# A change to a kernel

A Trainium2 kernel in Tile for eight cores. Each change is traced through the code before it is run; then its result is given, and at the end why.

## The inputs

From the reference program:

~~~python
kernel_name = 'mk_seq_postln_d1_jaxref_r8_846206'
~~~

The reference program's inputs, by name, type and shape, before any split over the cores:

~~~text
L0_attn_X: bfloat16 [2, 1024, 256]
L0_attn_ln_g: bfloat16 [256]
L0_attn_ln_b: bfloat16 [256]
L0_attn_Wq: bfloat16 [256, 256]
L0_attn_bq: bfloat16 [256]
L0_attn_Wk: bfloat16 [256, 256]
L0_attn_bk: bfloat16 [256]
L0_attn_Wv: bfloat16 [256, 256]
L0_attn_bv: bfloat16 [256]
L0_attn_Wo: bfloat16 [256, 256]
L0_attn_bo: bfloat16 [256]
L0_ffn_U: bfloat16 [8, 256, 64]
L0_ffn_V: bfloat16 [8, 64, 256]
L0_ffn_W1: bfloat16 [256, 256]
L0_ffn_b1: bfloat16 [256]
L0_ffn_W2: bfloat16 [256, 8]
L0_ffn_b2: bfloat16 [8]
~~~

## The kernel

This version passes the check below.

~~~python
import concourse.bass as bass
import concourse.tile as tile
from concourse import mybir
F32 = mybir.dt.float32
BF16 = mybir.dt.bfloat16
I32 = mybir.dt.int32
ALU = mybir.AluOpType
ACTF = mybir.ActivationFunctionType
AX = mybir.AxisListType
SHIFT = 28.0
FB_ENGINES = (mybir.EngineType.PE, mybir.EngineType.DVE, mybir.EngineType.Activation, mybir.EngineType.Pool, mybir.EngineType.SP)
NEG = -1.0e30
SUM_MIN, SUM_MAX = 1.0e-30, 1.0e30
ALL_OK = 0x47000000
def input_shard_spec():
    return {"L0_attn_X": ("core_a", None, None)}
def kernel(tc, ins, outs):
    nc = tc.nc
    X = ins["L0_attn_X"]
    out = outs[0]
    with tc.sbuf_pool(name="cst", bufs=1) as cst, tc.sbuf_pool(name="wk", bufs=2) as wk, \
            tc.sbuf_pool(name="pp", bufs=4) as pp, \
            tc.psum_pool(name="ps_s", bufs=2) as ps_s, tc.psum_pool(name="ps_m", bufs=2) as ps_m, \
            tc.psum_pool(name="ps_a", bufs=2) as ps_a, \
            tc.manual_schedule(engines={mybir.EngineType.PE, mybir.EngineType.Pool, mybir.EngineType.DVE, mybir.EngineType.Activation}):
        def T(shape, dt, name):
            return cst.tile(shape, dt, name=name)
        x2 = X[0, :, :]
        xT = [T([128, 2, 512], BF16, "xT%d" % n) for n in range(2)]
        xr = [T([128, 4, 256], BF16, "xr%d" % n) for n in range(2)]
        xo = T([128, 2, 1, 256], BF16, "xo")
        wq = T([128, 2, 256], BF16, "wq")
        wkk = T([128, 2, 256], BF16, "wkk")
        wv = T([128, 2, 256], BF16, "wv")
        wo = T([128, 2, 256], BF16, "wo")
        w1 = T([128, 2, 256], BF16, "w1")
        w2 = T([128, 2, 8], BF16, "w2")
        u_sb = T([128, 2, 8, 64], BF16, "u_sb")
        vT = T([128, 2, 512], BF16, "vT")
        g = T([128, 2], BF16, "g")
        b = T([128, 2], BF16, "b")
        bq = T([128, 2], BF16, "bq")
        bv = T([128, 2], BF16, "bv")
        b1 = T([128, 2], BF16, "b1")
        bo = T([1, 256], BF16, "bo")
        b2 = T([1, 8], BF16, "b2")
        def wap(n):
            return ins[n].rearrange("(t p) e -> p t e", p=128)
        def vap(n):
            return ins[n].rearrange("(t p) -> p t", p=128)
        def xr_load(n):
            nc.scalar.dma_start(out=xr[n][:], in_=x2[512 * n:512 * (n + 1), :].rearrange("(t p) d -> p t d", p=128))
        nc.gpsimd.dma_start(out=g[:], in_=vap("L0_attn_ln_g"))
        xr_load(0)
        nc.sync.dma_start(out=wkk[:], in_=wap("L0_attn_Wk"))
        nc.sync.dma_start_transpose(out=xT[0][:], in_=x2[0:512, :])
        nc.scalar.dma_start(out=wq[:], in_=wap("L0_attn_Wq"))
        nc.scalar.dma_start(out=wv[:], in_=wap("L0_attn_Wv"))
        nc.scalar.preload_act_table_set("natural_log_exp_and_others")
        onesb = T([128, 128], BF16, "onesb")
        ident = T([128, 128], BF16, "ident")
        cen = T([128, 2, 128], BF16, "cen")
        negt = T([128, 132], BF16, "negt")
        Lw = T([128, 132], BF16, "Lw")
        L = T([128, 128], BF16, "L")
        pidx = T([128, 1], I32, "pidx")
        m_eo = T([128, 2], F32, "m_eo")
        eps = T([128, 1], F32, "eps")
        ones48 = T([128, 48], BF16, "ones48")
        vp = T([128, 8, 8, 48], BF16, "vp")
        gf = T([128, 2], F32, "gf")
        gd = T([128, 2], BF16, "gd")
        gq = T([128, 2, 256], BF16, "gq")
        gv = T([128, 2, 256], BF16, "gv")
        nc.vector.memset(onesb[:], 1.0)
        nc.vector.memset(cen[:, 1, :], -1.0 / 256)
        nc.vector.memset(eps[:], 1e-5)
        nc.vector.memset(ones48[:], 1.0)
        nc.vector.memset(ones48[:, 16:32], 0.0)
        nc.gpsimd.iota(pidx[:], pattern=[[0, 1]], base=0, channel_multiplier=1)
        nc.gpsimd.affine_select(out=ident[:], in_=onesb[:], pattern=[[-1, 128]], compare_op=ALU.is_equal,
                                fill=0.0, base=0, channel_multiplier=1)
        nc.gpsimd.dma_start(out=b[:], in_=vap("L0_attn_ln_b"))
        nc.gpsimd.dma_start(out=bq[:], in_=vap("L0_attn_bq"))
        nc.gpsimd.tensor_scalar(out=cen[:, 0, :], in0=ident[:], scalar1=-1.0 / 256, scalar2=None, op0=ALU.add)
        nc.gpsimd.memset(negt[:], NEG)
        for r in range(4):
            nc.gpsimd.affine_select(out=Lw[32 * r:32 * r + 32, :], in_=negt[32 * r:32 * r + 32, :], pattern=[[1, 132]],
                                    compare_op=ALU.is_gt, fill=0.0, base=-3, channel_multiplier=-4)
        nc.gpsimd.memset(vp[:, 0:4, :, 16:32], 0.0)
        nc.gpsimd.dma_start(out=bv[:], in_=vap("L0_attn_bv"))
        nc.gpsimd.dma_start(out=b1[:], in_=vap("L0_ffn_b1"))
        nc.gpsimd.memset(vp[:, 4:8, :, 16:32], 0.0)
        nc.gpsimd.dma_start(out=bo[:], in_=ins["L0_attn_bo"][:].unsqueeze(0))
        nc.gpsimd.dma_start(out=w2[:], in_=wap("L0_ffn_W2"))
        nc.gpsimd.dma_start(out=b2[:], in_=ins["L0_ffn_b2"][:].unsqueeze(0))
        Mw = T([128, 516], F32, "Mw")
        nc.gpsimd.memset(Mw[:], NEG)
        nc.gpsimd.affine_select(out=Mw[:], in_=Mw[:], pattern=[[1, 516]], compare_op=ALU.is_gt, fill=0.0, base=-3, channel_multiplier=-4)
        b1f = T([128, 2], F32, "b1f")
        nc.gpsimd.tensor_copy(out=b1f[:], in_=b1[:])
        xr_load(1)
        nc.sync.dma_start_transpose(out=xT[1][:], in_=x2[512:1024, :])
        nc.sync.dma_start(out=wo[:], in_=wap("L0_attn_Wo"))
        pid_sp = nc.sync.partition_id()
        c_sp = pid_sp % 4
        nc.sync.dma_start(
            out=xo[:],
            in_=x2.rearrange("(h p c) d -> p h c d", h=2, c=4)[:, :, bass.ds(c_sp, 1), :],
        )
        for t in range(2):
            nc.sync.dma_start(out=u_sb[:, t, :, :], in_=ins["L0_ffn_U"].rearrange("k (t p) r -> t p k r", p=128)[t])
        nc.sync.dma_start(out=w1[:], in_=wap("L0_ffn_W1"))
        nc.sync.dma_start_transpose(out=vT[:], in_=ins["L0_ffn_V"].rearrange("k r d -> (k r) d"))
        st = T([128, 8, 6], F32, "st")
        mv = T([128, 8, 2], F32, "mv")
        rk = T([128, 8], F32, "rk")
        rhi = T([128, 8], BF16, "rhi")
        rlo = T([128, 8], BF16, "rlo")
        lnv = T([128, 8], F32, "lnv")
        def stats_dve(ts):
            for t in ts:
                nc.vector.bn_stats(out=st[:, t, :], in_=xr[t // 4][:, t % 4, :])
            for t in ts:
                nc.vector.bn_aggr(out=mv[:, t, :], in_=st[:, t, :])
        def stats_act(n):
            s = slice(4 * n, 4 * n + 4)
            nc.scalar.activation(out=lnv[:, s], in_=mv[:, s, 1], func=ACTF.Ln, bias=eps[:, 0:1])
            nc.scalar.activation(out=rk[:, s], in_=lnv[:, s], func=ACTF.Exp, scale=-0.5)
        def split(n):
            s = slice(4 * n, 4 * n + 4)
            nc.vector.tensor_copy(out=rhi[:, s], in_=rk[:, s])
            nc.vector.tensor_tensor(out=rlo[:, s], in0=rk[:, s], in1=rhi[:, s], op=ALU.subtract)
        def stile():
            return ps_s.tile([128, 2, 512], F32, name="s")
        def mtile(shape, dt=F32):
            return ps_m.tile(shape, dt, name="m")
        def atile():
            return ps_a.tile([128, 512], F32, name="acc")
        ck = T([128, 2, 256], BF16, "ck")
        cq = T([128, 2, 256], BF16, "cq")
        cv = T([128, 2, 256], BF16, "cv")
        kT = T([128, 2, 1024], BF16, "kT")
        qm = T([128, 2, 2, 256], BF16, "qm")
        cqv = T([128, 2], F32, "cqv")
        pbv = T([128, 2], F32, "pbv")
        cvb = T([128, 2], BF16, "cvb")
        def rB(n, p):
            for i in range(2):
                for t in range(4):
                    nc.tensor.matmul(p[:, 128 * t:128 * (t + 1)],
                                     lhsT=(rhi, rlo)[i][:, 4 * n + t:4 * n + t + 1].broadcast_to([128, 128]), rhs=ident[:],
                                     start=i == 0 and t == 0, stop=i == 1, skip_group_check=True)
        def kmm(n, T_, dst):
            for kt in range(2):
                nc.tensor.matmul(dst, lhsT=ck[:, kt, 128 * T_:128 * (T_ + 1)], rhs=xT[n][:, kt, :], start=kt == 0, stop=kt == 1)
        def qmm(h, T_, dst):
            for kt in range(2):
                nc.tensor.matmul(dst, lhsT=cq[:, kt, 128 * T_:128 * (T_ + 1)],
                                 rhs=xT[h][:, kt, :].rearrange("p (i c) -> p c i", c=4)[:, bass.ds(c_pe, 1), :],
                                 start=kt == 0, stop=kt == 1)
        def vmm(t, dst):
            for kt in range(2):
                nc.tensor.matmul(dst, lhsT=xT[t // 4][:, kt, 128 * (t % 4):128 * (t % 4 + 1)], rhs=cv[:, kt, :],
                                 start=kt == 0, stop=kt == 1)
        def vevac(t, src, eng):
            dst = vp[:, t, :, :].rearrange("p a (e x) -> p a e x", x=16)[:, :, 0:3:2, :]
            src = src.rearrange("p (a e d) -> p a e d", e=2, d=16)
            if eng is nc.scalar:
                nc.scalar.mul(out=dst, in_=src, mul=rk[:, t:t + 1])
            else:
                eng.tensor_scalar(out=dst, in0=src, scalar1=rk[:, t:t + 1], scalar2=None, op0=ALU.mult)
        def qevac(h, q, rbs):
            qt = wk.tile([128, 2, 128], F32, name="qt")
            qb = wk.tile([128, 2, 128], BF16, name="qb")
            rown = rbs.rearrange("p (i c) -> p c i", c=4)[:, bass.ds(c_dve, 1), :]
            nc.vector.tensor_tensor(out=qt[:], in0=q, in1=rown.broadcast_to([128, 2, 128]), op=ALU.mult)
            nc.vector.tensor_scalar(out=qb[:, 0, :], in0=qt[:, 0, :], scalar1=cqv[:, 0:1], scalar2=None, op0=ALU.add)
            if True:
                nc.vector.tensor_scalar(out=qb[:, 1, :], in0=qt[:, 1, :], scalar1=cqv[:, 1:2], scalar2=None, op0=ALU.add)
            for e in range(2):
                nc.vector.tensor_scalar(out=qm[:, :, e, 128 * h:128 * (h + 1)], in0=qb[:], scalar1=m_eo[:, e:e + 1],
                                        scalar2=None, op0=ALU.mult)
        def dummy(dst, n, width=512):
            for _ in range(n):
                nc.tensor.matmul(dst[:, 0:width], lhsT=onesb[:], rhs=onesb[:, 0:1].broadcast_to([128, width]), start=True, stop=True)
        if True:
            sA, sB = stile(), stile()
            dummy(sA[:, 1, :], 10)
            pid_pe = nc.tensor.partition_id()
            c_pe = pid_pe % 4
            pid_dve = nc.vector.partition_id()
            c_dve = pid_dve % 4
            nc.vector.tensor_scalar(out=pidx[:], in0=pidx[:], scalar1=16, scalar2=None, op0=ALU.bitwise_and)
            nc.vector.tensor_scalar(out=m_eo[:, 0:1], in0=pidx[:], scalar1=0.0, scalar2=None, op0=ALU.is_equal)
            nc.vector.tensor_scalar(out=m_eo[:, 1:2], in0=pidx[:], scalar1=0.0, scalar2=None, op0=ALU.is_gt)
            nc.vector.tensor_copy(out=gf[:], in_=g[:])
            nc.vector.tensor_scalar(out=gd[:], in0=g[:], scalar1=1.0 / 256, scalar2=None, op0=ALU.mult)
            pc_k = atile()
            for kt in range(2):
                nc.tensor.matmul(pc_k[:, 0:256], lhsT=gd[:, kt:kt + 1].broadcast_to([128, 128]), rhs=wkk[:, kt, :],
                                 start=kt == 0, stop=kt == 1)
            dummy(sA[:, 1, :], 3)
            stats_dve(range(4))
            stats_act(0)
            def gam(dst, src):
                for t in range(2):
                    nc.vector.tensor_scalar(out=dst[:, t, :], in0=src[:, t, :], scalar1=gf[:, t:t + 1], scalar2=None, op0=ALU.mult)
            def center(dst, src, ps):
                pc = ps.rearrange("p (m e) -> p m e", m=2)
                for mt in range(2):
                    for kt in range(2):
                        nc.tensor.matmul(pc[:, mt, :], lhsT=cen[:, 0 if mt == kt else 1, :], rhs=src[:, kt, :],
                                         start=kt == 0, stop=kt == 1)
                nc.scalar.copy(out=dst[:], in_=pc)
            gam(gq, wq)
            for t in range(2):
                nc.vector.scalar_tensor_tensor(out=ck[:, t, :], in0=wkk[:, t, :], scalar=gf[:, t:t + 1], in1=pc_k[:, 0:256],
                                               op0=ALU.mult, op1=ALU.subtract)
            center(cq, gq, sA[:, 0, :])
            split(0)
            gam(gv, wv)
            kmm(0, 0, sB[:, 0, :])
            rb0, rbs0 = atile(), T([128, 512], F32, "rbs0")
            rB(0, rb0)
            nc.scalar.copy(out=rbs0[:], in_=rb0[:])
            pcv = mtile([128, 512])
            center(cv, gv, pcv[:])
            pb = mtile([128, 4])
            for i, w in enumerate((wq, wv)):
                for T_ in range(2):
                    for kt in range(2):
                        nc.tensor.matmul(pb[:, 2 * i + T_:2 * i + T_ + 1], lhsT=w[:, kt, 128 * T_:128 * (T_ + 1)], rhs=b[:, kt:kt + 1],
                                         start=kt == 0, stop=kt == 1)
            pq0 = atile()
            pq0v = pq0[:, 0:256].rearrange("p (t i) -> p t i", t=2)
            for T_ in range(2):
                qmm(0, T_, pq0v[:, T_:T_ + 1, :])
            nc.vector.tensor_copy(out=L[:].unsqueeze(1), in_=Lw[:, bass.ds(3 - c_dve, 128)].unsqueeze(1))
            nc.vector.tensor_tensor(out=cqv[:], in0=pb[:, 0:2], in1=bq[:], op=ALU.add)
            nc.vector.tensor_copy(out=pbv[:], in_=pb[:, 2:4])
            nc.vector.tensor_tensor(out=kT[:, 0, 0:512], in0=sB[:, 0, :], in1=rbs0[:], op=ALU.mult)
            qevac(0, pq0v, rbs0[:])
            pv = [mtile([128, 2, 256]), None]
            for j in range(2):
                vmm(j, pv[0][:, j, :])
            kt1 = mtile([128, 512])
            kmm(0, 1, kt1[:])
            pv[1] = atile()[:].rearrange("p (a b) -> p a b", a=2)
            for j in range(2):
                vmm(2 + j, pv[1][:, j, :])
            for t in range(2):
                vevac(t, pv[0][:, t, :], nc.scalar)
            for t in range(2):
                vevac(2 + t, pv[1][:, t, :], nc.vector)
            nc.vector.tensor_tensor(out=kT[:, 1, 0:512], in0=kt1[:], in1=rbs0[:], op=ALU.mult)
            stats_dve(range(4, 8))
        uT = T([128, 4, 256], BF16, "uT")
        rbs1 = T([128, 512], F32, "rbs1")
        pq1 = []
        def f_qmm1():
            pq1.append(mtile([128, 2, 128]))
            for T_ in range(2):
                qmm(1, T_, pq1[0][:, T_:T_ + 1, :])
        def f_rb1():
            split(1)
            nc.vector.tensor_tensor(out=cvb[:], in0=pbv[:], in1=bv[:], op=ALU.add)
            p = mtile([128, 512])
            rB(1, p)
            nc.vector.tensor_copy(out=rbs1[:], in_=p[:])
            qevac(1, pq1[0][:], rbs1[:])
        def f_k1(T_):
            def f():
                pk = mtile([128, 512])
                kmm(1, T_, pk[:])
                nc.vector.tensor_tensor(out=kT[:, T_, 512:1024], in0=pk[:], in1=rbs1[:], op=ALU.mult)
            return f
        def f_v1(tt):
            def f():
                pv = mtile([128, 2, 256])
                for j in range(2):
                    vmm(2 * tt + j, pv[:, j, :])
                for j in range(2):
                    vevac(2 * tt + j, pv[:, j, :], nc.vector)
            return f
        def f_u(jj):
            def f():
                pu = mtile([128, 2, 256], BF16)
                for j in range(2):
                    for dt in range(2):
                        nc.tensor.transpose(pu[:, j, 128 * dt:128 * (dt + 1)],
                                            u_sb[:, dt, 4 * jj + 2 * j:4 * jj + 2 * j + 2, :].rearrange("p k r -> p (k r)"), ident[:])
                nc.vector.tensor_copy(out=uT[:, 2 * jj:2 * jj + 2, :], in_=pu[:])
            return f
        yo = [T([128, 256], BF16, "y0"), T([128, 256], BF16, "y1")]
        avs = [T([128, 2, 128], BF16, "av%d" % h) for h in range(2)]
        recs = [T([128, 2, 128], F32, "rec%d" % h) for h in range(2)]
        pairs = []
        order = [(0, T_, e, 0) for T_ in range(2) for e in range(2)]
        order += [(1, T_, e, c) for c in range(2) for T_ in range(2) for e in range(2)]
        for h, T_, e, c in order:
            segs, off = [], 0
            for t in range(4 * c, 4 * c + 4):
                c0 = 32 * (t - 4 * h) if t // 4 == h else 0
                segs.append((t, c0, 128 - c0, off))
                off += 128 - c0
            pairs.append((h, T_, e, segs, off, e == 0 and c == 0, e == 1 and c == h))
        S_t, P_t, acc_t = {}, {}, {}
        def emit_S(k, rp):
            h, T_, e, segs, width, first, last = pairs[k]
            if rp == 0:
                P_t[k] = pp.tile([128, 4, 512], BF16, name="P")
            S = stile()
            if k > 0 and rp == 0:
                dummy(S[:, 0, :], 1, 256 if width == 512 else 160)
                if k in (3, 4):
                    dummy(S[:, 0, :], 2)
            for (t, c0, w, off) in segs:
                diag = t // 4 == h
                for rr in range(2):
                    r = 2 * rp + rr
                    nc.tensor.matmul(S[:, rr, off:off + w], lhsT=kT[32 * r:32 * r + 32, T_, 128 * t:128 * (t + 1)],
                                     rhs=qm[32 * r:32 * r + 32, T_, e, 128 * h + c0:128 * h + c0 + w],
                                     start=True, stop=not diag, skip_group_check=True)
                if diag:
                    for rr in range(2):
                        r = 2 * rp + rr
                        nc.tensor.matmul(S[:, rr, off:off + 32], lhsT=L[32 * r:32 * r + 32, :],
                                         rhs=ident[32 * r:32 * r + 32, 32 * r:32 * r + 32], start=False, stop=True,
                                         skip_group_check=True)
            nc.scalar.activation(out=P_t[k][:, 2 * rp:2 * rp + 2, 0:width], in_=S[:, :, 0:width], func=ACTF.Exp,
                                 scale=0.25, bias=-SHIFT)
        def emit_PV(k):
            h, T_, e, segs, width, first, last = pairs[k]
            if first:
                acc_t[h, T_] = atile()
            acc = acc_t[h, T_]
            P = P_t[k]
            for (t, c0, w, off) in segs:
                for o in range(2):
                    for r in range(4):
                        lhsT = vp[:, t, 4 * T_ + r, 16 * e:16 * e + 32] if o == 0 else ones48[:, 16 * e:16 * e + 32]
                        nc.tensor.matmul(acc[32 * r:32 * r + 32, 128 * o + c0:128 * o + c0 + w], lhsT=lhsT, rhs=P[:, r, off:off + w],
                                         start=first and t == 0 and o == 0, stop=True, skip_group_check=True,
                                         tile_position=(0, 32 * r))
        def fin(h, T_):
            def f():
                acc = acc_t[h, T_]
                nc.vector.reciprocal(out=recs[h][:, T_, :], in_=acc[:, 128:256])
                nc.vector.tensor_tensor(out=avs[h][:, T_, :], in0=acc[:, 0:128], in1=recs[h][:, T_, :], op=ALU.mult)
            return f
        def ln(src, dst, nm, bias):
            s6 = wk.tile([128, 6], F32, name=nm + "s")
            m2 = wk.tile([128, 2], F32, name=nm + "m")
            l = wk.tile([128, 1], F32, name=nm + "l")
            r = wk.tile([128, 1], F32, name=nm + "r")
            nc.vector.bn_stats(out=s6[:], in_=src)
            nc.vector.bn_aggr(out=m2[:], in_=s6[:])
            nc.scalar.activation(out=l[:], in_=m2[:, 1:2], func=ACTF.Ln, bias=bias)
            nc.scalar.activation(out=r[:], in_=l[:], func=ACTF.Exp, scale=-0.5)
            nc.vector.tensor_scalar(out=dst, in0=src, scalar1=m2[:, 0:1], scalar2=r[:, 0:1],
                                    op0=ALU.subtract, op1=ALU.mult)
        shares = {}
        def tail(h, share=None):
            def pm(big=False):
                if h == 1 and big:
                    return stile()[:, 0, :]
                return mtile([128, 512])[:]
            po = pm(True)[:, 0:256]
            x1 = wk.tile([128, 256], BF16, name="x1")
            x1T = wk.tile([128, 2, 128], BF16, name="x1T")
            hT = wk.tile([128, 2, 128], BF16, name="hT")
            nm = wk.tile([128, 1], F32, name="nm")
            ex = wk.tile([128, 8], BF16, name="ex")
            es = wk.tile([128, 1], F32, name="es")
            vxs = wk.tile([128, 512], F32, name="vxs")
            if share is None:
                share = (wk.tile([128, 1], F32, name="ee"), wk.tile([128, 256], BF16, name="x1e"),
                         wk.tile([128, 4, 128], BF16, name="vx"))
            ee, x1e, vx = share
            shares[h] = share
            def s0():
                nc.tensor.matmul(po, lhsT=ident[:], rhs=xo[:, h, 0, :], start=True, stop=False)
                for T_ in range(2):
                    nc.tensor.matmul(po, lhsT=cvb[:, T_:T_ + 1].broadcast_to([128, 128]), rhs=wo[:, T_, :], start=False, stop=False)
                nc.tensor.matmul(po, lhsT=onesb[0:1, :], rhs=bo[:], start=False, stop=False)
            def s1():
                for T_ in range(2):
                    nc.tensor.matmul(po, lhsT=avs[h][:, T_, :], rhs=wo[:, T_, :], start=False, stop=T_ == 1)
                ln(po, x1[:], "l1", eps[:, 0:1])
            def s2():
                pt = mtile([128, 2, 128], BF16)
                for dt in range(2):
                    nc.tensor.transpose(pt[:, dt, :], x1[:, 128 * dt:128 * (dt + 1)], ident[:])
                nc.vector.tensor_copy(out=x1T[:], in_=pt[:])
            def s3():
                ph = [pm(True)[:, 0:128], pm()[:, 0:128]]
                for mt in range(2):
                    for kt in range(2):
                        nc.tensor.matmul(ph[mt], lhsT=w1[:, kt, 128 * mt:128 * (mt + 1)], rhs=x1T[:, kt, :],
                                         start=kt == 0, stop=kt == 1)
                    if h == 1 and mt == 1:
                        nc.scalar.activation(out=hT[:, mt, :], in_=ph[mt], func=ACTF.Relu, bias=b1f[:, mt:mt + 1])
                    else:
                        nc.vector.tensor_scalar(out=hT[:, mt, :], in0=ph[mt], scalar1=b1f[:, mt:mt + 1], scalar2=0.0,
                                                op0=ALU.add, op1=ALU.max)
            def s4():
                pl = mtile([128, 8])
                nc.tensor.matmul(pl[:], lhsT=onesb[0:1, :], rhs=b2[:], start=True, stop=False)
                for mt in range(2):
                    nc.tensor.matmul(pl[:], lhsT=hT[:, mt, :], rhs=w2[:, mt, :], start=False, stop=mt == 1)
                pvx = pm(True)
                for j in range(4):
                    for kt in range(2):
                        nc.tensor.matmul(pvx[:, 128 * j:128 * (j + 1)], lhsT=vT[:, kt, 128 * j:128 * (j + 1)], rhs=x1T[:, kt, :],
                                         start=kt == 0, stop=kt == 1)
                nc.vector.tensor_reduce(out=nm[:], in_=pl[:], axis=AX.X, op=ALU.max, negate=True)
                nc.scalar.activation(out=ex[:], in_=pl[:], func=ACTF.Exp, bias=nm[:])
                if h == 0:
                    nc.vector.tensor_copy(out=vxs[:], in_=pvx)
                else:
                    nc.scalar.copy(out=vxs[:], in_=pvx)
                nc.vector.tensor_reduce(out=es[:], in_=ex[:], axis=AX.X, op=ALU.add)
                nc.vector.tensor_scalar(out=x1e[:], in0=x1[:], scalar1=es[:], scalar2=None, op0=ALU.mult)
                nc.vector.scalar_tensor_tensor(out=ee[:], in0=es[:], scalar=1e-5, in1=es[:], op0=ALU.mult, op1=ALU.mult)
            peb = []
            def s5():
                p = mtile([128, 512])
                peb.append(p)
                for k in range(8):
                    nc.tensor.matmul(p[64 * (k % 2):64 * (k % 2) + 64, 128 * (k // 2):128 * (k // 2 + 1)],
                                     lhsT=ex[:, k:k + 1].broadcast_to([128, 64]),
                                     rhs=ident[:], start=True, stop=True, skip_group_check=True)
                for jj in range(2):
                    nc.vector.tensor_tensor(out=vx[:, 2 * jj:2 * jj + 2, :].rearrange("p a b -> p (a b)"),
                                            in0=p[:, 256 * jj:256 * (jj + 1)], in1=vxs[:, 256 * jj:256 * (jj + 1)], op=ALU.mult)
            def s6():
                pf = pm(True)[:, 0:256]
                nc.tensor.matmul(pf, lhsT=ident[:], rhs=x1e[:], start=True, stop=False)
                for j in range(4):
                    nc.tensor.matmul(pf, lhsT=vx[:, j, :], rhs=uT[:, j, :], start=False, stop=j == 3)
                ln(pf, yo[h][:], "l2", ee[:, 0:1])
            return [s0, s1, s2, s3, s4, s5, s6]
        ok = [T([128, 2, 128], BF16, "ok%d" % h) for h in range(2)]
        okn = [T([1, 1], F32, "okn%d" % h) for h in range(2)]
        flag = {}
        def guard(h, T_):
            def f():
                a = wk.tile([128, 128], F32, name="ga")
                c = wk.tile([128, 128], F32, name="gc")
                rec = recs[h][:, T_, :]
                nc.gpsimd.tensor_scalar(out=a[:], in0=rec, scalar1=1.0 / SUM_MAX, scalar2=None, op0=ALU.is_ge)
                nc.gpsimd.tensor_scalar(out=c[:], in0=rec, scalar1=1.0 / SUM_MIN, scalar2=None, op0=ALU.is_le)
                nc.gpsimd.tensor_tensor(out=ok[h][:, T_, :], in0=a[:], in1=c[:], op=ALU.mult)
            return f
        def guard_sum(h):
            def f():
                p = mtile([1, 256])
                nc.tensor.matmul(p[:], lhsT=onesb[:, 0:1], rhs=ok[h][:].rearrange("p a b -> p (a b)"), start=True, stop=True)
                nc.vector.tensor_reduce(out=okn[h][:], in_=p[:], axis=AX.X, op=ALU.add)
                flag[h] = nc.values_load(okn[h][:].bitcast(I32), engines=FB_ENGINES, min_val=0, max_val=ALL_OK,
                                         skip_runtime_bounds_check_because="the count of a 0/1 tile lies in its bounds")
            return f
        xnm, xsm, xP, xPT = T([128, 1], F32, "xnm"), T([128, 1], F32, "xsm"), T([128, 2, 512], BF16, "xP"), T([128, 4, 128], BF16, "xPT")
        xq, xV = T([128, 4, 128], BF16, "xq"), T([128, 8, 176], BF16, "xV")
        xS, mk = T([128, 2, 512], F32, "xS"), T([128, 512], F32, "mk")
        qflat = qm[:].rearrange("p t e i -> p (t e) i")
        vflat = vp[:].rearrange("p t a x -> p t (a x)")
        def exact(h):
            n = 512 * (h + 1)
            xSf, xPf = xS[:].rearrange("p a b -> p (a b)")[:, 0:n], xP[:].rearrange("p a b -> p (a b)")[:, 0:n]
            nc.vector.tensor_copy(out=mk[:].unsqueeze(1), in_=Mw[:, bass.ds(3 - c_dve, 512)].unsqueeze(1))
            nc.vector.memset(avs[h][:], 0.0)
            nc.vector.memset(xq[:], 0.0)
            with tc.For_i(0, 4, 1) as i:
                T_ = i // 2
                acc = atile()
                for r in range(4):
                    R = slice(32 * r, 32 * r + 32)
                    nc.vector.tensor_copy(out=xq[R, r:r + 1, :], in_=qflat[R, bass.ds(i, 1), 128 * h:128 * h + 128])
                nc.vector.tensor_copy(out=xV[:, 0:4 * h + 4, :], in_=vflat[:, 0:4 * h + 4, bass.ds(192 * T_ + 16 * (i % 2), 176)])
                for r in range(4):
                    R = slice(32 * r, 32 * r + 32)
                    for c in range(h + 1):
                        S = mtile([128, 512])
                        nc.tensor.matmul(S[:].unsqueeze(1), lhsT=xq[:, r, :], rhs=kT[:, bass.ds(T_, 1), 512 * c:512 * c + 512],
                                         start=True, stop=True)
                        if c == h:
                            nc.vector.tensor_tensor(out=xS[:, c, :], in0=S[:], in1=mk[:], op=ALU.add)
                        else:
                            nc.vector.tensor_copy(out=xS[:, c, :], in_=S[:])
                    nc.vector.tensor_reduce(out=xnm[:], in_=xSf, axis=AX.X, op=ALU.max, negate=True)
                    nc.vector.tensor_scalar(out=xnm[:], in0=xnm[:], scalar1=0.25, scalar2=None, op0=ALU.mult)
                    nc.scalar.activation(out=xPf, in_=xSf, func=ACTF.Exp, scale=0.25, bias=xnm[:])
                    nc.vector.tensor_reduce(out=xsm[:], in_=xPf, axis=AX.X, op=ALU.add)
                    nc.vector.reciprocal(out=xsm[:], in_=xsm[:])
                    nc.vector.tensor_scalar(out=xPf, in0=xPf, scalar1=xsm[:], scalar2=None, op0=ALU.mult)
                    for c in range(h + 1):
                        pt = mtile([128, 4, 128], BF16)
                        for j in range(4):
                            nc.tensor.transpose(pt[:, j, :], xP[:, c, 128 * j:128 * (j + 1)], ident[:])
                        nc.vector.tensor_copy(out=xPT[:], in_=pt[:])
                        for j in range(4):
                            nc.tensor.matmul(acc[R, 0:128], lhsT=xV[:, 4 * c + j, 48 * r:48 * r + 32],
                                             rhs=xPT[:, j, :], start=c == 0 and j == 0, stop=c == h and j == 3,
                                             skip_group_check=True, tile_position=(0, 32 * r))
                av = avs[h][:, bass.ds(T_, 1), :]
                nc.vector.tensor_tensor(out=av, in0=acc[:, 0:128].unsqueeze(1), in1=av, op=ALU.add)
        tails = {}
        def start_tail(h, n):
            def f():
                tails[h] = tail(h)
                for i in range(n):
                    tails[h][i]()
            return f
        def st_(h, i):
            return lambda: tails[h][i]()
        def f_dummy(n, width=512):
            def f():
                d = mtile([128, 512])
                dummy(d, n, width)
            return f
        def fallback(h, n):
            with tc.If(flag[h] < ALL_OK, preferred_fallthrough_block=False):
                exact(h)
                ts = tail(h, shares[h])
                for i in range(n):
                    ts[i]()
        pre = {1: [lambda: stats_act(1)]}
        fill = {0: [f_qmm1], 1: [f_rb1], 3: [fin(0, 0), fin(0, 1), guard(0, 0), guard(0, 1), f_k1(0)],
                4: [start_tail(0, 2), f_k1(1)], 5: [f_v1(2), st_(0, 2)], 6: [f_u(0), st_(0, 3), f_v1(3)],
                7: [f_u(1), st_(0, 4)], 8: [st_(0, 5)], 9: [fin(1, 0), guard(1, 0), st_(0, 6), guard_sum(0)],
                11: [fin(1, 1), guard(1, 1)]}
        N = len(pairs)
        emit_S(0, 0)
        emit_S(0, 1)
        for k in range(N):
            for f in pre.get(k, []):
                f()
            if k + 1 < N:
                emit_S(k + 1, 0)
                emit_S(k + 1, 1)
            else:
                fallback(0, 7)
                start_tail(1, 1)()
            emit_PV(k)
            for f in fill.get(k, []):
                f()
        tails[1][1]()
        tails[1][2]()
        tails[1][3]()
        guard_sum(1)()
        tails[1][4]()
        tails[1][5]()
        fallback(1, 6)
        tails[1][6]()
        ev = [T([128, 8, 256], BF16, "ev0"), T([128, 8, 256], BF16, "ev1")]
        with tc.collective(replica_groups=[list(range(8))], shared_outs=[ev[0][:], ev[1][:]], sems=2) as cc:
            for h in range(2):
                inc = cc.remote_dma_broadcast_einops(ev[h][:], yo[h][:], remote_sem=cc.sems[h], repeat="R p f -> S p R f")
                cc.wait_inc(cc.sems[h], inc, acquire=[ev[h][:]])
        for h in range(2):
            dst = out.rearrange("b (h p c) d -> h p b (c d)", h=2, p=128, c=4)[h]
            (nc.sync if h == 0 else nc.scalar).dma_start(out=dst, in_=ev[h][:].rearrange("p (b c) d -> p b (c d)", b=2))
~~~

## The check

Each version is built for the chip and then run in the instruction-level simulator with its race detector on. The run must end, and the outputs must be finite and agree with the reference within bounds. A version can fail by a data race, a semaphore race, a deadlock, NaN or inf, wrong values, a read of memory that it has not written, or a refusal by the build. The simulator fills memory that was never written with NaN and refuses most reads of bytes that still belong to an earlier tile. Tile gives a tile its slot at its first write; tiles of one tag take their slots in the order in which the code first writes them, while other ready work may be reordered; a deadlock over slots is found when the kernel is built.

## Change 1, to the kernel above

~~~diff
--- before.py
+++ after.py
@@ -269,6 +269,13 @@
             rB(1, p)
             nc.vector.tensor_copy(out=rbs1[:], in_=p[:])
             qevac(1, pq1[0][:], rbs1[:])
+        xob = T([128, 2, 256], BF16, "xob")
+        def f_cbo():
+            p = mtile([128, 512])
+            for T_ in range(2):
+                nc.tensor.matmul(p[:, 0:256], lhsT=cvb[:, T_:T_ + 1].broadcast_to([128, 128]), rhs=wo[:, T_, :], start=T_ == 0, stop=False)
+            nc.tensor.matmul(p[:, 0:256], lhsT=onesb[0:1, :], rhs=bo[:], start=False, stop=True)
+            nc.vector.tensor_tensor(out=xob[:], in0=xo[:, :, 0, :], in1=p[:, 0:256].unsqueeze(1).broadcast_to([128, 2, 256]), op=ALU.add)
         def f_k1(T_):
             def f():
                 pk = mtile([128, 512])
@@ -306,15 +313,15 @@
                 off += 128 - c0
             pairs.append((h, T_, e, segs, off, e == 0 and c == 0, e == 1 and c == h))
         S_t, P_t, acc_t = {}, {}, {}
+        DUM = {1: (160, 1), 2: (160, 1), 3: (256, 1), 4: (512, 2)}
         def emit_S(k, rp):
             h, T_, e, segs, width, first, last = pairs[k]
             if rp == 0:
                 P_t[k] = pp.tile([128, 4, 512], BF16, name="P")
             S = stile()
             if k > 0 and rp == 0:
-                dummy(S[:, 0, :], 1, 256 if width == 512 else 160)
-                if k in (3, 4):
-                    dummy(S[:, 0, :], 2)
+                w, n = DUM.get(k, (0, 0))
+                dummy(S[:, 0, :], n, w)
             for (t, c0, w, off) in segs:
                 diag = t // 4 == h
                 for rr in range(2):
@@ -349,21 +356,23 @@
                 nc.vector.reciprocal(out=recs[h][:, T_, :], in_=acc[:, 128:256])
                 nc.vector.tensor_tensor(out=avs[h][:, T_, :], in0=acc[:, 0:128], in1=recs[h][:, T_, :], op=ALU.mult)
             return f
-        def ln(src, dst, nm, bias):
+        def ln_tiles(nm):
+            return wk.tile([128, 2], F32, name=nm + "m"), wk.tile([128, 1], F32, name=nm + "r")
+        def ln_a(src, mr, nm, bias):
             s6 = wk.tile([128, 6], F32, name=nm + "s")
-            m2 = wk.tile([128, 2], F32, name=nm + "m")
             l = wk.tile([128, 1], F32, name=nm + "l")
-            r = wk.tile([128, 1], F32, name=nm + "r")
             nc.vector.bn_stats(out=s6[:], in_=src)
-            nc.vector.bn_aggr(out=m2[:], in_=s6[:])
-            nc.scalar.activation(out=l[:], in_=m2[:, 1:2], func=ACTF.Ln, bias=bias)
-            nc.scalar.activation(out=r[:], in_=l[:], func=ACTF.Exp, scale=-0.5)
-            nc.vector.tensor_scalar(out=dst, in0=src, scalar1=m2[:, 0:1], scalar2=r[:, 0:1],
+            nc.vector.bn_aggr(out=mr[0][:], in_=s6[:])
+            nc.scalar.activation(out=l[:], in_=mr[0][:, 1:2], func=ACTF.Ln, bias=bias)
+            nc.scalar.activation(out=mr[1][:], in_=l[:], func=ACTF.Exp, scale=-0.5)
+        def ln_b(src, mr, dst):
+            nc.vector.tensor_scalar(out=dst, in0=src, scalar1=mr[0][:, 0:1], scalar2=mr[1][:, 0:1],
                                     op0=ALU.subtract, op1=ALU.mult)
         shares = {}
         def tail(h, share=None):
+            redo = share is not None
             def pm(big=False):
-                if h == 1 and big:
+                if h == 1 and big and not redo:
                     return stile()[:, 0, :]
                 return mtile([128, 512])[:]
             po = pm(True)[:, 0:256]
@@ -374,20 +383,19 @@
             ex = wk.tile([128, 8], BF16, name="ex")
             es = wk.tile([128, 1], F32, name="es")
             vxs = wk.tile([128, 512], F32, name="vxs")
-            if share is None:
-                share = (wk.tile([128, 1], F32, name="ee"), wk.tile([128, 256], BF16, name="x1e"),
-                         wk.tile([128, 4, 128], BF16, name="vx"))
-            ee, x1e, vx = share
-            shares[h] = share
+            ee = wk.tile([128, 1], F32, name="ee")
+            x1e = wk.tile([128, 256], BF16, name="x1e")
+            vx = wk.tile([128, 4, 128], BF16, name="vx")
+            mr1 = ln_tiles("l1")
+            mr2 = share[1] if redo else ln_tiles("l2")
             def s0():
-                nc.tensor.matmul(po, lhsT=ident[:], rhs=xo[:, h, 0, :], start=True, stop=False)
-                for T_ in range(2):
-                    nc.tensor.matmul(po, lhsT=cvb[:, T_:T_ + 1].broadcast_to([128, 128]), rhs=wo[:, T_, :], start=False, stop=False)
-                nc.tensor.matmul(po, lhsT=onesb[0:1, :], rhs=bo[:], start=False, stop=False)
+                nc.tensor.matmul(po, lhsT=ident[:], rhs=xob[:, h, :], start=True, stop=False)
             def s1():
                 for T_ in range(2):
                     nc.tensor.matmul(po, lhsT=avs[h][:, T_, :], rhs=wo[:, T_, :], start=False, stop=T_ == 1)
-                ln(po, x1[:], "l1", eps[:, 0:1])
+                ln_a(po, mr1, "l1", eps[:, 0:1])
+            def s1b():
+                ln_b(po, mr1, x1[:])
             def s2():
                 pt = mtile([128, 2, 128], BF16)
                 for dt in range(2):
@@ -435,12 +443,15 @@
                     nc.vector.tensor_tensor(out=vx[:, 2 * jj:2 * jj + 2, :].rearrange("p a b -> p (a b)"),
                                             in0=p[:, 256 * jj:256 * (jj + 1)], in1=vxs[:, 256 * jj:256 * (jj + 1)], op=ALU.mult)
             def s6():
-                pf = pm(True)[:, 0:256]
+                pf = share[0] if redo else pm(True)[:, 0:256]
+                shares[h] = (pf, mr2)
                 nc.tensor.matmul(pf, lhsT=ident[:], rhs=x1e[:], start=True, stop=False)
                 for j in range(4):
                     nc.tensor.matmul(pf, lhsT=vx[:, j, :], rhs=uT[:, j, :], start=False, stop=j == 3)
-                ln(pf, yo[h][:], "l2", ee[:, 0:1])
-            return [s0, s1, s2, s3, s4, s5, s6]
+                ln_a(pf, mr2, "l2", ee[:, 0:1])
+            def s7():
+                ln_b(shares[h][0], mr2, yo[h][:])
+            return [s0, s1, s1b, s2, s3, s4, s5, s6, s7]
         ok = [T([128, 2, 128], BF16, "ok%d" % h) for h in range(2)]
         okn = [T([1, 1], F32, "okn%d" % h) for h in range(2)]
         flag = {}
@@ -458,6 +469,9 @@
                 p = mtile([1, 256])
                 nc.tensor.matmul(p[:], lhsT=onesb[:, 0:1], rhs=ok[h][:].rearrange("p a b -> p (a b)"), start=True, stop=True)
                 nc.vector.tensor_reduce(out=okn[h][:], in_=p[:], axis=AX.X, op=ALU.add)
+            return f
+        def load_flag(h):
+            def f():
                 flag[h] = nc.values_load(okn[h][:].bitcast(I32), engines=FB_ENGINES, min_val=0, max_val=ALL_OK,
                                          skip_runtime_bounds_check_because="the count of a 0/1 tile lies in its bounds")
             return f
@@ -521,39 +535,44 @@
                 dummy(d, n, width)
             return f
         def fallback(h, n):
+            load_flag(h)()
             with tc.If(flag[h] < ALL_OK, preferred_fallthrough_block=False):
                 exact(h)
                 ts = tail(h, shares[h])
                 for i in range(n):
                     ts[i]()
-        pre = {1: [lambda: stats_act(1)]}
-        fill = {0: [f_qmm1], 1: [f_rb1], 3: [fin(0, 0), fin(0, 1), guard(0, 0), guard(0, 1), f_k1(0)],
-                4: [start_tail(0, 2), f_k1(1)], 5: [f_v1(2), st_(0, 2)], 6: [f_u(0), st_(0, 3), f_v1(3)],
-                7: [f_u(1), st_(0, 4)], 8: [st_(0, 5)], 9: [fin(1, 0), guard(1, 0), st_(0, 6), guard_sum(0)],
-                11: [fin(1, 1), guard(1, 1)]}
+        pos = {(0, "a"): [f_qmm1], (1, "m"): [lambda: stats_act(1)], (1, "c"): [f_rb1], (2, "c"): [fin(0, 0), guard(0, 0)],
+               (3, "a"): [f_k1(0)], (3, "c"): [fin(0, 1), guard(0, 1)], (4, "a"): [f_cbo],
+               (5, "a"): [start_tail(0, 3)], (5, "c"): [f_v1(2), guard_sum(0)], (6, "a"): [f_v1(3)], (6, "c"): [st_(0, 3)],
+               (7, "a"): [st_(0, 4)], (7, "c"): [f_u(0), f_u(1)], (8, "a"): [st_(0, 5)], (8, "c"): [f_k1(1)],
+               (9, "c"): [fin(1, 0), guard(1, 0), st_(0, 6)], (10, "c"): [st_(0, 7)],
+               (11, "a"): [start_tail(1, 1)], (11, "c"): [fin(1, 1), guard(1, 1), st_(0, 8)]}
         N = len(pairs)
+        def at(k, x):
+            for f in pos.get((k, x), []):
+                f()
         emit_S(0, 0)
         emit_S(0, 1)
         for k in range(N):
-            for f in pre.get(k, []):
-                f()
+            at(k, "m")
             if k + 1 < N:
                 emit_S(k + 1, 0)
+            at(k, "a")
+            if k + 1 < N:
                 emit_S(k + 1, 1)
-            else:
-                fallback(0, 7)
-                start_tail(1, 1)()
             emit_PV(k)
-            for f in fill.get(k, []):
-                f()
+            at(k, "c")
         tails[1][1]()
+        fallback(0, 9)
         tails[1][2]()
         tails[1][3]()
+        tails[1][4]()
         guard_sum(1)()
-        tails[1][4]()
         tails[1][5]()
-        fallback(1, 6)
         tails[1][6]()
+        tails[1][7]()
+        fallback(1, 8)
+        tails[1][8]()
         ev = [T([128, 8, 256], BF16, "ev0"), T([128, 8, 256], BF16, "ev1")]
         with tc.collective(replica_groups=[list(range(8))], shared_outs=[ev[0][:], ev[1][:]], sems=2) as cc:
             for h in range(2):
~~~

### Trace

1. Hunks in order.
   - `xob` (bf16, 1024 bytes per partition) and `f_cbo` are new, with one tile of tag `m`.
   - `DUM` cuts the dummy matmuls into `S`.
   - `ln` splits into `ln_a` and `ln_b`, with tiles `l1m`, `l1r`, `l2m`, `l2r` made ahead by `ln_tiles`.
   - In a redo, `tail` takes tag `m` instead of `s`. `ee`, `x1e` and `vx` become private, and the shared pair is now `(pf, mr2)`.
   - `s0` becomes one matmul from `xob`; stages `s1b` and `s7` appear, making nine.
   - `values_load` moves into `load_flag`, called by `fallback`.
   - `pos` replaces `pre`/`fill`; `fallback(0, 9)` follows `tails[1][1]`, and `fallback(1, 8)` precedes `tails[1][8]`.

2. `f_cbo` operands. The matmuls put cvb·wo plus bo into `p[:, 0:256]`: start at `T_ == 0`, stop on the `bo` matmul, 1 KiB of one bank. The DVE add reads `xo[:, :, 0, :]` (SBUF, [128, 2, 256]) and one PSUM operand repeated over the middle dimension, and writes bf16 to SBUF. The Trainium skill's PSUM page allows a VectorE instruction one tensor input from PSUM, and there is only one. `cvb` is written in `f_rb1` at (1, "c"), `f_cbo` runs at (4, "a"), and the first reader of `xob` is `s0` at (5, "a"). `xo`, `wo` and `bo` come from DMAs issued near the top, and Tile supplies those waits. The sum is rounded once more to bf16; x1 after the layer norm is bf16 too, so this is of the same size as existing rounding.

3. Dummies. For k = 1, `w, n = 160, 1`; for k = 4, `512, 2`; for k = 5..11 `n` is 0, so `range(0)` never slices `dst`. Was a dummy needed to fill bytes that the exp reads? Width is the sum of the segment widths. For k = 0, c0 = 0, 32, 64, 96 gives 128+96+64+32 = 320; for k = 5 it is 4·128 = 512. The segments tile `0:width` exactly with `start=True`. The names `w` and `n` are local, and `w` is rebound by the segment loop. Nothing depended on the dummies.

4. Producers against consumers in the new positions, with emit_S(k+1) inside trip k.
   - Trip 0: pq1 is written at (0, "a") and read by `qevac(1)` at (1, "c"). `stats_act(1)` at (1, "m") precedes `split(1)`.
   - Trip 3: emit_S(4) reads qm for h = 1, written at (1, "c"). (3, "a") writes kT[:, 0, 512:1024], first read by emit_S(8) in trip 7.
   - emit_S(10), in trip 9, reads kT[:, 1, 512:1024], written by `f_k1(1)` at (8, "c").
   - PV(8) reads vp t = 4..7; `f_v1(2)` at (5, "c") writes 4 and 5, `f_v1(3)` at (6, "a") writes 6 and 7.
   - `uT` is written at (7, "c"); the tail list has s0, s1, s1b, s2, s3, s4, s5, s6, s7 at indices 0..8, so s6 runs at (10, "c") and s7 at (11, "c").
   - `fin(0, 0)` at (2, "c") follows PV(1), `fin(0, 1)` at (3, "c") follows PV(3); `start_tail(0, 3)` reads both halves of avs[0] at (5, "a").
   - `guard_sum(0)` at (5, "c") follows both guards.

   Each read has its writer earlier in the text.

5. Slots of tag `acc`: acc(0,0) from k = 0 until (2, "c"), acc(0,1) from k = 2 until (3, "c"), acc(1,0) from k = 4 until (9, "c"), acc(1,1) from k = 6 until (11, "c"). Never more than two. `exact(0)` asks for one after both have been finished.

6. Slots of tag `m`, the tight place. `pf` of tail 0 is an `m` tile written at (10, "c"), and the redo's s6 and s7 use it again through `share[0]`. It is therefore held through `fallback(0, 9)`, leaving one slot. Does any stage in there need two at once?
   - `exact(0)`: `S` is evacuated by DVE before the next `S` or `pt`; `pt` is copied to `xPT` before the next one. One is enough.
   - s0 to s1b: `po` alone. s2: `pt` alone.
   - s3: both `ph` tiles are created, but a slot is given at first write. ph[0] is evacuated inside mt = 0, and ph[1] is first written at mt = 1.
   - s4: PE writes `pl`, then `pvx`. The readers of `pl` are the DVE max and the ACT exp, and neither needs `pvx`; the DVE max stands before the `vxs` copy on its queue. So PE stalls and resumes; there is no cycle.
   - s5: `p`, after `pvx` is copied. s6 writes `pf` itself.

   Between (10, "c") and the fallback, tail 1 writes only `po`, which is an `s` tile. The count holds at two.

7. Slots of tag `s`: tail 1's `po` is first written at (11, "a"), after emit_S(11, 1). It needs the slot of S(11, 0), whose exp on ACT waits on nothing later. It stays live until `tails[1][2]`, past fallback 0; the redo there has h = 0, for which `pm` takes `m`, so no `s` slot is requested there. Later ph[0] and pvx come in turn. pf1 is held from `tails[1][7]` until `tails[1][8]`, and the redo of h = 1 uses `m`, of which both slots are free.

8. `wk` tags have two slots each. `l1m`/`l1r`: tail 0's pair is read last at (5, "a"); tail 1's is written by s1 and read after fallback 0; the redo's pair takes tail 0's slot. `l2m`/`l2r`: only tails 0 and 1 make them. `x1` to `vx` in `tail`: tail 1 first writes them after the redo, when tail 0's are released.

9. Redo values. In `fallback(0, 9)` all nine stages run, and s7 rewrites yo[0] from `shares[0]`. In `fallback(1, 8)` stages 0..7 run, rewriting pf1 and mr2, and then `tails[1][8]` reads `shares[1][0]` and the outer `mr2`, which is the same tile as `share[1]`. If the branch is skipped, the first pass's values stand. The now private `ee`, `x1e`, `vx` are read by s6 in the same pass that wrote them.

10. Accumulation bits. tail 1's `po` gets `start=True` in s0 and is closed in s1, in a bank of its own; PV(11) goes to an `acc` bank between them. By the skill's PSUM page, `first_mm` clears only its own bank and written quadrants, so no open group loses its bits.

11. `load_flag` reads `okn[h]` right before each If. okn[0] is written at (5, "c"), and `guard_sum(1)` precedes `fallback(1, 8)`, after both guards for h = 1. The added SBUF is 1 KiB, and the visible tiles are far from the partition limit.

12. Weighing: no fault was found. The riskiest access is `pf = share[0] if redo`, which pins one of two `m` slots through a whole redo; it closes because s3 evacuates ph[0] before `ph[1]` is written, and because the readers of `pl` in s4 do not wait on `pvx`. The forecast is a pass, with slot pressure around the If as the remaining doubt.

Verdict before the run: it passes the check (chance of passing: 83 in 100).

### Result

The version deadlocked.

~~~text
concourse.bass_interp.DeadlockException: Deadlock detected!
Tile m_1351 (needed by I-1333, BassTileLoopBlock from kernel.py::489) is waiting for a slot of tag 'm' (without tag= or offset=, a tile's tag is its name) of pool 'ps_m' (bufs=2); only 1 of that tag's slots is held (by m_1246), but this control-flow block can't start until as many are free as its body uses.
If the tiles on a line above must be live at the same time, raise bufs= for their tag or give some of them another tag.
Core 0, ins I-1441, InstMatmult from kernel.py::392 deadlocked waiting for instruction I-1333, BassTileLoopBlock from kernel.py::489 to start in instruction I-1441
Core 0, ins I-1441, InstMatmult from kernel.py::392 deadlocked waiting for instruction I-1418, InstMatmult from kernel.py::515 to start in instruction I-1441
Core 0, ins I-1442, InstMatmult from kernel.py::395 deadlocked waiting for instruction I-1427, InstTensorTensor from kernel.py::522 to complete in instruction I-1442
Core 0, ins I-1442, InstMatmult from kernel.py::395 deadlocked waiting for instruction I-1441, InstMatmult from kernel.py::392 to start in instruction I-1442
Core 0, ins I-1442, InstMatmult from kernel.py::395 deadlocked waiting for instruction I-1418, InstMatmult from kernel.py::515 to start in instruction I-1442
Core 0, ins I-1443, InstMatmult from kernel.py::395 deadlocked waiting for instruction I-1427, InstTensorTensor from kernel.py::522 to complete in instruction I-1443
Core 0, ins I-1443, InstMatmult from kernel.py::395 deadlocked waiting for instruction I-1418, InstMatmult from kernel.py::515 to start in instruction I-1443
Core 0, ins I-1443, InstMatmult from kernel.py::395 deadlocked waiting for instruction I-1442, InstMatmult from kernel.py::395 to start in instruction I-1443
Core 0, ins I-1446, InstBNStats from kernel.py::364 deadlocked waiting for instruction I-1443, InstMatmult from kernel.py::395 to complete in instruction I-1446
[cut]
~~~

## Trying a fix

The message says that the loop block at kernel.py::489, the `For_i` of `exact`, wants the tag `m` slots its body uses; `m_1246` holds one of two. The body makes several `m` tiles (`S`, `pt`), so it asks for both. Step 6 let one suffice by evacuation order, but a block reserves before starting. At `fallback(0, 9)` the only `m` tile still needed is tail 0's `pf`, so `m_1246` is likely it: written at (10, "c"), reused by the redo's s6 through `share[0]`, which stands behind the loop. Neither can move; the change's `pf = share[0] if redo else pm(True)[:, 0:256]` set it off. `pf` can take a tag that the If does not request. Tag `s` is one, and tail 1's `pf` already uses it. The message is cut.

~~~diff
--- before.py
+++ after.py
@@ -444,5 +444,5 @@
                                             in0=p[:, 256 * jj:256 * (jj + 1)], in1=vxs[:, 256 * jj:256 * (jj + 1)], op=ALU.mult)
             def s6():
-                pf = share[0] if redo else pm(True)[:, 0:256]
+                pf = share[0] if redo else stile()[:, 0, 0:256]
                 shares[h] = (pf, mr2)
                 nc.tensor.matmul(pf, lhsT=ident[:], rhs=x1e[:], start=True, stop=False)
~~~

Both `m` slots are now free when either loop starts. The new risk is tag `s`: tail 0's `pf` follows the exp of S(11, 0), tail 1's `po` that of S(11, 1), so both slots are held through `fallback(0, 9)`. The redo and `exact` request no `s` tile, and tail 1's ph[0] comes after `pf` and `po` end. PSUM totals stay unchanged. A fault hidden behind the deadlock remains possible, but a pass is likelier. Chance of passing: 84 in 100.

The patched version passed the check.

The run confirms that taking `pf` out of tag `m` lets the build finish; it was not on a chip, and nothing printed shows whether the If's arm ran. The patch cures the fault, keeping the change whole; tail 0's `pf` takes a free `s` slot across `fallback(0, 9)`. "Neither can move" overstates: all nine stages run in that redo, so it could take its own `pf`, with `shares[0]` updated for s7.

## Why change 1 failed

The rule that decides the case is the message's own: a control-flow block whose tiles of a tag are all made inside its body starts only when as many slots of that tag are free as its body uses. A tile used before the loop and again after it, by work that has to stay behind the loop, gives up no slot for it.

Before the change, `ln` read `pf` to the end inside `s6`, and `shares` held only `wk` tiles, so no `m` tile was live across the loop of `exact(0)`.

On a chip. The build stops while the instructions are being ordered, so no program exists and nothing reaches a chip.

The trace in hindsight. Step 6 went wrong. It found the right tile, "held through `fallback(0, 9)`, leaving one slot", and then closed on "`S` is evacuated by DVE before the next `S` or `pt`" and "One is enough". That counts the tiles live at one moment, as in straight-line code, and does not ask what `tc.For_i` needs in order to start. "The count holds at two" therefore does not settle a block whose body uses both slots while another tile lives across it.

The difference could be read from the code: the change splits `ln`, so that `s7` reads `pf` in a later stage, and puts `pf` into `shares`, from which the redo of `fallback(0, 9)` writes it again behind the loop. That carries a PSUM tile of a two-slot tag across a loop.

Step 12 ranked the right access as the riskiest but closed it with the evacuation order in s3 and s4, which comes after the loop. Step 7 holds and carries the patched version: the redo requests no `s` slot, so tail 0's `pf` and tail 1's `po` can hold both across the If.

To carry over. When a change keeps a pool tile live across an If or a loop, compare the tag's `bufs`, less the tiles held across that the block's body does not use, with how many of that tag's slots the body uses, by the rule the message states; peak liveness inside the body does not answer it.
